# A change to a kernel

A Trainium2 kernel in Tile for eight cores. Each change is traced through the code before it is run; then its result is given, and at the end why.

## The inputs

From the reference program:

~~~python
kernel_name = 'mk_early_fusion_d1_tok_img768_r4_1ec06c'
~~~

The reference program's inputs, by name, type and shape, before any split over the cores:

~~~text
x: bfloat16 [32, 3, 224, 224]
txt: bfloat16 [32, 77, 192]
L0_tok_W: bfloat16 [192, 768]
L0_tok_b: bfloat16 [192]
L0_attn_qkv_w: bfloat16 [576, 192]
L0_attn_proj_w: bfloat16 [192, 192]
L0_attn_proj_b: bfloat16 [192]
L0_attn_rpe_w: bfloat16 [16, 8]
L0_ffn_w1: bfloat16 [512, 192, 16]
L0_ffn_w2: bfloat16 [192, 512, 16]
~~~

## The kernel

This version passes the check below. Parts that the changes do not touch are left out, as marked.

~~~python
import numpy as np
import ml_dtypes
import concourse.bass as bass
import concourse.tile as tile
from concourse import mybir
F32, BF16, F16 = mybir.dt.float32, mybir.dt.bfloat16, mybir.dt.float16
ALU = mybir.AluOpType
ACTF = mybir.ActivationFunctionType
SHARD = ("core_a", "core_b", "hbm")
NT = 1092
PADT = 1096
M23 = 12582912.0
ZS = 1.625 / 3.0
GROUP = [list(range(8))]
def input_shard_spec():
    return {
        "x": (SHARD, None, None, None),
        "txt": (SHARD, None, None),
        "L0_ffn_w1": (SHARD, None, None),
        "L0_ffn_w2": (SHARD, None, None),
    }
def _kclass(k):
    r = k % 3
    if r == 2:
        return "A", (k - 8) // 3
    if r == 0:
        return "B", (k - 9) // 3
    return "C", (k - 7) // 3
# ... lines 29 to 42 left out
    oh = np.zeros((2, 3, 16, 8, 256), np.float32)
# ... lines 44 to 48 left out
    mk = np.zeros((2, 3, 16, 8, 2, 16), np.float32)
# ... lines 50 to 70 left out
        np.eye(128, dtype=np.float16),
# ... lines 72 to 75 left out
def kernel(tc: tile.TileContext, ins: dict, outs: list) -> None:
    nc = tc.nc
    V, A, G, T = nc.vector, nc.scalar, nc.gpsimd, nc.tensor
# ... lines 79 to 89 left out
    with es:
        P = lambda **kw: es.enter_context(tc.tile_pool(**kw))
        ET = mybir.EngineType
        per = P(name="per", bufs=1)
        at = P(name="at", bufs=1)
        ps = P(name="ps", bufs=1, space=bass.MemoryType.PSUM)
        idb = per.tile([128, 256], BF16, name="idb")
        idh = per.tile([128, 128], F16, name="idh")
        cf = per.tile([128, 32], F32, name="cf")
        w1g = per.tile([128, 26, 8, 64], F16, name="w1g")
        wg2 = per.tile([128, 8, 68 * 24 + 48], F16, name="wg2")
        h = per.tile([128, 9, 192], F32, name="h")
        OT = per.tile([128, 3, PADT], BF16, name="OT")
        wp = per.tile([128, 3, 192], BF16, name="wp")
        st = per.tile([128, 9, 6], F32, name="st")
        mv = per.tile([128, 9, 2], F32, name="mv")
        rstd = per.tile([128, 9], F32, name="rstd")
        negc2 = per.tile([128, 192], F32, name="negc2")
        negc1 = per.tile([128, 4], F32, name="negc1")
        oh = at.tile([96, 8, 256], BF16, name="oh")
        mk = at.tile([96, 256], BF16, name="mk")
        qk = at.tile([128, 2, 3, PADT], BF16, name="qk")
        qT, kT = qk[:, 0], qk[:, 1]
        kS = at.tile([128, 3, 4, 32], BF16, name="kS")
        vv = at.tile([128, 4, 2, 12, 32], BF16, name="vv")
        vS = at.tile([128, 4, 12, 32], BF16, name="vS")
        onz = at.tile([128, 5, 32], BF16, name="onz")
        rz = at.tile([128, 4, 2, 3, 16], BF16, name="rz")
        PS = at.tile([128, 3, 4, 273], BF16, name="PS")
        ld_es = contextlib.ExitStack()
        ld = ld_es.enter_context(tc.tile_pool(name="ld", bufs=1))
        with tc.manual_schedule(engines={ET.PE, ET.DVE, ET.Activation}):
            U = ld.tile([128, 13312], F16, name="U")
# ... lines 123 to 125 left out
            jk = ld.tile([128, 512], BF16, name="jk")
            V.memset(jk[:], 0.0)
            pj = ps.tile([128, 512], F32, tag="m", name="pj")
            for i in range(12):
                T.matmul(pj[:], lhsT=jk[:, 0:128], rhs=jk[:], start=True, stop=True)
            for c in range(3):
                (nc.sync, nc.scalar, nc.sync)[c].dma_start(out=xp[:, c], in_=x[:, c].rearrange("b (m r) w -> b m (r w)", r=8))
            nc.gpsimd.dma_start(out=idb[:], in_=d_idb[:, :])
            wn0 = ld.tile([128, 768], BF16, name="wn0")
            wn1 = ld.tile([64, 768], BF16, name="wn1")
            nc.scalar.dma_start(out=wn0[:], in_=ins["L0_tok_W"][0:128, :])
            nc.sync.dma_start(out=wn1[:], in_=ins["L0_tok_W"][128:192, :])
            tb = ld.tile([128, 192], BF16, name="tb")
            nc.gpsimd.dma_start(out=tb[:], in_=ins["L0_tok_b"][None, :].to_broadcast([128, 192]))
            qkvn = ld.tile([96, 6, 192], BF16, name="qkvn")
            nc.sync.dma_start(out=qkvn[:], in_=ins["L0_attn_qkv_w"].rearrange("(t p) d -> p t d", p=96))
            nc.gpsimd.dma_start(out=cf[:], in_=d_cf[:, :])
            XT = ld.tile([128, 2, 3344], BF16, name="XT")
            for b in range(4):
                V.memset(XT[:, :, 819 * b + 588 : 819 * b + 819 if b < 3 else 3344], 0.0)
            Tt = ld.tile([128, 9, 192], BF16, name="Tt")
            G.tensor_copy(out=Tt[:], in_=tb[:].unsqueeze(1).to_broadcast([128, 9, 192]))
            w1n = ld.tile([64, 192, 16], BF16, name="w1n")
            w2n = ld.tile([96, 128, 16], BF16, name="w2n")
            Tv = Tt[:].rearrange("p (c s) f -> p c s f", s=3)
            for b in range(4):
                for c in range(3):
# ... lines 153 to 158 left out
                    if a0 % 3:
                        e0 = min(l1, a0 + 3 - a0 % 3)
                        segs.append((a0, e0))
                        a0 = e0
                    e1 = a0 + (l1 - a0) // 3 * 3
                    if e1 > a0:
                        segs.append((a0, e1))
                    if l1 > e1:
                        segs.append((e1, l1))
                    for s0, s1 in segs:
                        src = txt[b, s0 + 364 * c - 273 * b - 196 : s1 + 364 * c - 273 * b - 196, :]
# ... lines 170 to 176 left out
            wqa = ld.tile([128, 2, 12, 32], BF16, name="wqa")
            wqb = ld.tile([128, 2, 12, 32], BF16, name="wqb")
            wva = ld.tile([128, 192], BF16, name="wva")
            wvb = ld.tile([128, 192], BF16, name="wvb")
            xa = ld.tile([128, PADT], BF16, name="xa")
            xb = ld.tile([128, PADT], BF16, name="xb")
# ... lines 183 to 186 left out
            rp = ld.tile([128, 8], BF16, name="rp")
# ... lines 188 to 195 left out
            prn = ld.tile([96, 2, 192], BF16, name="prn")
            nc.sync.dma_start(out=prn[:], in_=ins["L0_attn_proj_w"].rearrange("(t p) d -> p t d", p=96))
            pb = ld.tile([96, 2, 1], BF16, name="pb")
            nc.sync.dma_start(out=pb[:], in_=ins["L0_attn_proj_b"].rearrange("(t p o) -> p t o", p=96, o=1))
            nc.sync.dma_start(out=idh[:], in_=d_idh[:, :])
            dr = ld.tile([128, 8], F32, name="dr")
            rp32 = ld.tile([128, 8], F32, name="rp32")
# ... lines 203 to 213 left out
            prp = ld.tile([96, 2, 12, 32], BF16, name="prp")
# ... lines 215 to 217 left out
            cm = ld.tile([128, 17], F16, name="cm")
# ... lines 219 to 221 left out
            def xcopy(c):
                V.tensor_copy(out=xc[:, c].rearrange("p w (i j) -> p w i j", i=8), in_=xp[:, c].rearrange("p (i w j) -> p w i j", i=8, j=16))
            def warm(n, tag="m"):
                pj = ps.tile([128, 512], F32, tag=tag, name="pj")
                for i in range(n):
                    T.matmul(pj[:], lhsT=jk[:, 0:128], rhs=jk[:], start=True, stop=True)
            def xtrans(c):
                for hf in range(2):
                    pt = ps.tile([128, 7, 4, 14, 2], BF16, tag=("on", "od", "lb", "m", "on", "od")[2 * c + hf], name="ptx")
# ... lines 231 to 240 left out
            wt = ld.tile([128, 6, 192], BF16, name="wt")
# ... lines 242 to 246 left out
            for q0 in (0, 3):
                pt = ps.tile([128, 3, 192], BF16, tag="S", bufs=2, name="ptw")
# ... lines 249 to 255 left out
            def embed(c, s):
                t = 3 * c + s
                ph = ps.tile([128, 192], F32, tag=("on", "od", "lb")[s], name="ph")
                for q in range(6):
                    e0 = 3 * (364 * c + s) + q // 2
                    T.matmul(ph[:], lhsT=XT[:, q % 2, e0 : e0 + 1144 : 9], rhs=wt[:, q, :], start=q == 0, stop=False)
                T.matmul(ph[:], lhsT=idb[:, 0:128], rhs=Tt[:, t, :], start=False, stop=True)
                return ph
            def stats(c, s, ph):
                t = 3 * c + s
                A.copy(out=h[0:122, t, :], in_=ph[0:122, :])
                V.bn_stats(out=st[0:122, t, :], in_=ph[0:122, :])
            def rst(c):
                for s in range(3):
                    V.bn_aggr(out=mv[0:122, 3 * c + s, :], in_=st[0:122, 3 * c + s, :])
                sl = slice(3 * c, 3 * c + 3)
                A.activation(out=rstd[0:122, sl], in_=mv[0:122, sl, 1], func=ACTF.Ln, bias=cf[0:122, 25:26])
                A.activation(out=rstd[0:122, sl], in_=rstd[0:122, sl], func=ACTF.Exp, scale=-0.5)
            def norm_dve(c):
                xs = ld.tile([128, 3, 192], BF16, tag="xs", bufs=2, name="xs")
                for s in range(3):
                    t = 3 * c + s
                    V.tensor_scalar(out=xs[0:122, s, :], in0=h[0:122, t, :], scalar1=mv[0:122, t, 0:1], scalar2=rstd[0:122, t : t + 1],
                                    op0=ALU.subtract, op1=ALU.mult)
                return xs
            def norm_T(c, xs):
                pab = ps.tile([128, 2, 3, 122], BF16, tag="m", name="pab")
                for s in range(3):
                    T.transpose(pab[:, 0, s, :], xs[0:122, s, 0:128], idb[0:122, 0:122])
                for s in range(3):
                    T.transpose(pab[0:64, 1, s, :], xs[0:122, s, 128:192], idb[0:122, 0:122])
                V.tensor_copy(out=xa[:, 364 * c : 364 * c + 366].rearrange("p (q s) -> p q s", s=3), in_=pab[:, 0].rearrange("p s q -> p q s"))
                A.copy(out=xb[0:64, 364 * c : 364 * c + 366].rearrange("p (q s) -> p q s", s=3), in_=pab[0:64, 1].rearrange("p s q -> p q s"))
            def qkproj(c):
                for g in range(3):
                    if g < 2:
                        pq_ = ps.tile([128, 2, 512], F32, tag="S", bufs=2, name="pq")
                        pq = [pq_[:, 0], pq_[:, 1]]
                    else:
                        pq = [ps.tile([128, 512], F32, tag=("on", "od")[i], name="pq%d" % i) for i in range(2)]
                    for w_, x_ in ((wqa, xa), (wqb, xb)):
                        for i in range(2):
                            T.matmul(pq[i][:, 0:364], lhsT=w_[:, i, 4 * g : 4 * g + 4, :].rearrange("p h d -> p (h d)"), rhs=x_[:, 364 * c : 364 * c + 364],
                                     start=w_ is wqa, stop=w_ is wqb)
                    dst = qk[:, :, g, 364 * c : 364 * c + 364]
                    A.copy(out=dst[:, 0], in_=pq[0][:, 0:364])
                    V.tensor_copy(out=dst[:, 1], in_=pq[1][:, 0:364])
            def vproj(b):
                pv = ps.tile([128, 2, 192], F32, tag="m", name="pv")
                for jt in range(2):
                    j0 = 273 * b + 17 + 128 * jt
                    T.matmul(pv[:, jt, :], lhsT=xa[:, j0 : j0 + 128], rhs=wva[:], start=True, stop=False)
                    T.matmul(pv[:, jt, :], lhsT=xb[:, j0 : j0 + 128], rhs=wvb[:], start=False, stop=True)
                V.tensor_copy(out=vv[:, b, 0, :, 0:16], in_=pv[:, 0, :].rearrange("p (h d) -> p h d", d=16))
                A.copy(out=vv[:, b, 1, :, 0:16], in_=pv[:, 1, :].rearrange("p (h d) -> p h d", d=16))
            def wqkvT():
                pa = ps.tile([128, 6, 96], BF16, tag="S", bufs=2, name="pqa")
                pb2 = ps.tile([64, 6, 96], BF16, tag="S", bufs=2, name="pqb")
# ... lines 314 to 318 left out
            def wqkvE(i, pp):
                dst, dv = ((wqa[:], wva[:]), (wqb[0:64], wvb[0:64]))[i]
                sv = pp[i][:].rearrange("p t o -> p (t o)")
                if i == 0:
                    A.mul(out=dst[:, 0, :, 0:16], in_=sv[:, 0:192].rearrange("p (h d) -> p h d", d=16), mul=0.25)
                else:
                    V.tensor_scalar(out=dst[:, 0, :, 0:16], in0=sv[:, 0:192].rearrange("p (h d) -> p h d", d=16), scalar1=0.25, scalar2=None, op0=ALU.mult)
                E = (A.copy, V.tensor_copy)[i]
                E(out=dst[:, 1, :, 0:16], in_=sv[:, 192:384].rearrange("p (h d) -> p h d", d=16))
                E(out=dv, in_=sv[:, 384:576])
            idp, idn = idb[:, 0:128], idb[:, 128:256]
            wc1 = ld.tile([128, 26, 64], F16, name="wc1")
            wc2 = ld.tile([128, 68 * 24 + 48], F16, name="wc2")
            def job_w1(q0, tag="m"):
                q1 = min(q0 + 7, 26)
                pt = ps.tile([128, 8, 64], F32, tag=tag, name="pw1")
                parts = []
                for q in range(q0, q1):
                    o = pt[:, q - q0, :]
                    parts += [(o, q, 0, 128)] if q < 17 else [(o[0:64], 2 * (q - 17), 128, 192), (o[64:128], 2 * (q - 17) + 1, 128, 192)]
                for (oo, k, d0, d1) in parts:
                    mm = []
                    if k < 16:
                        mm.append((k, idp))
                    if 1 <= k < 17:
                        mm.append((k - 1, idn))
                    if k == 17:
                        mm = [(0, idp), (0, idn)]
                    for i, (kk, idx) in enumerate(mm):
                        T.matmul(oo, lhsT=w1n[:, d0:d1, kk], rhs=idx[0:64, 0:64], start=i == 0, stop=i == len(mm) - 1)
                A.copy(out=wc1[:, q0:q1, :], in_=pt[:, 0 : q1 - q0, :])
            pp = wqkvT()
            warm(5)
            for s in range(3):
# ... lines 353 to 359 left out
            rst(1)
            wqkvE(0, pp)
            wqkvE(1, pp)
            job_w1(0, "lb")
            norm_T(0, xs0)
# ... lines 365 to 369 left out
            job_w1(7, "on")
# ... lines 371 to 373 left out
            job_w1(14, "lb")
            norm_T(2, xs2_)
            qkproj(1)
            job_w1(21, "lb")
            vproj(0)
            qkproj(2)
            pv = ps.tile([128, 192], F32, tag="on", name="pvs")
            for b in range(4):
                o = slice(32 * b, 32 * b + 32)
                T.matmul(pv[o, :], lhsT=xa[:, 273 * b : 273 * b + 32], rhs=wva[:], start=True, stop=False)
                T.matmul(pv[o, :], lhsT=xb[:, 273 * b : 273 * b + 32], rhs=wvb[:], start=False, stop=True)
            V.tensor_scalar(out=kS[:].rearrange("p g b t -> p b g t"), in0=kT[:, :, 0:NT].rearrange("p g (b t) -> p b g t", b=4)[:, :, :, 0:32],
                            scalar1=dr[:, 7:8], scalar2=None, op0=ALU.add)
            for b in range(4):
                if b % 2:
                    A.activation(out=vS[:, b, :, 0:16], in_=pv[:].rearrange("p (h d) -> p h d", d=16), func=ACTF.Copy, scale=cf[:, 26 + b : 27 + b])
                else:
                    V.tensor_scalar(out=vS[:, b, :, 0:16], in0=pv[:].rearrange("p (h d) -> p h d", d=16), scalar1=cf[:, 26 + b : 27 + b], scalar2=None, op0=ALU.mult)
        es.enter_context(tc.manual_schedule(engines={ET.PE}))
        def job_g1():
            with tc.collective(replica_groups=GROUP, shared_outs=[U[:]], sems=1) as cc:
                (s1,) = cc.sems
                cc.remote_dma_broadcast_einops(wg1, wc1[:].rearrange("p a b -> p (a b)"), remote_sem=s1, repeat="R p f -> S p R f")
                cc.wait_inc(s1, 16, acquire=[U[:]])
            for r in range(8):
                G.tensor_copy(out=w1g[:, :, r, :], in_=wg1[:, r].rearrange("p (q o) -> p q o", o=64))
        job_g1()
        def job_w2(k0):
            k1 = min(k0 + 5, 17)
            pt = ps.tile([128, 512], F32, tag="m", name="pw2")
            for k in range(k0, k1):
                o = pt[:, 96 * (k - k0) : 96 * (k - k0) + 96]
                mm = ([(k, idp)] if k < 16 else []) + ([(k - 1, idn)] if k > 0 else [])
                for i, (kk, idx) in enumerate(mm):
                    T.matmul(o, lhsT=w2n[:, :, kk], rhs=idx[0:96, 0:96], start=i == 0, stop=i == len(mm) - 1)
            A.copy(out=wc2[:, 96 * k0 : 96 * k1], in_=pt[:, 0 : 96 * (k1 - k0)])
        def job_pc2():
            pc2 = ps.tile([128, 96], F32, tag="m", name="pc2")
            for k in range(17):
                T.matmul(pc2[:], lhsT=cm[:, k : k + 1].to_broadcast([128, 128]), rhs=wc2[:, 96 * k : 96 * k + 96], start=k == 0, stop=k == 16)
            sc2 = ld.tile([128, 24], F32, name="sc2")
            V.tensor_reduce(out=sc2[:], in_=pc2[:].rearrange("p (t o) -> p o t", t=4), axis=mybir.AxisListType.X, op=ALU.add)
            V.tensor_copy(out=wc2[:, 68 * 24 : 69 * 24], in_=sc2[:])
            V.tensor_sub(out=wc2[:, 69 * 24 :], in0=sc2[:], in1=wc2[:, 68 * 24 : 69 * 24])
# ... lines 418 to 422 left out
        def job_wp():
            pw = ps.tile([128, 3, 192], BF16, tag="m", name="pwp")
            for g in range(3):
                for t in range(2):
                    T.transpose(pw[:, g, 96 * t : 96 * t + 96], prp[:, t, 4 * g : 4 * g + 4, :].rearrange("p h d -> p (h d)"), idb[0:96, 0:96])
            A.copy(out=wp[:], in_=pw[:])
        def s_pair(hp):
            return ps.tile([128, 2, 512], F32, tag="S", bufs=2, name="S%d" % hp)
        def skips(g):
            for hp in range(2):
                S = s_pair(hp)
                for b in range(4):
                    o = slice(32 * b, 32 * b + 32)
                    for i in range(2):
                        hh = 2 * hp + i
                        r = slice(32 * hh, 32 * hh + 32)
                        T.matmul(S[o, i, 0:17], lhsT=kT[r, g, 273 * b : 273 * b + 32], rhs=qT[r, g, 273 * b : 273 * b + 17], start=True, stop=True)
                        T.matmul(S[o, i, 17:273], lhsT=kS[r, g, b, :], rhs=qT[r, g, 273 * b + 17 : 273 * b + 273], start=True, stop=True)
                A.activation(out=PS[:, g, 2 * hp : 2 * hp + 2], in_=S[:, :, 0:273], func=ACTF.Exp)
        def lookup(b, g, D, h2):
            lb = ps.tile([96, 2, 256], F32, tag="lb", name="lb")
            for hh in range(2):
                T.matmul(lb[:, hh, :], lhsT=rz[:, 2 * h2 + hh].rearrange("p a m x -> p (a m x)"),
                         rhs=qT[:, g, 273 * b + 17 : 273 * b + 273], start=True, stop=True)
            V.tensor_mul(out=D[:, 2 * h2 : 2 * h2 + 2, :], in0=lb[:], in1=mk[:].unsqueeze(1).to_broadcast([96, 2, 256]))
        def new_D():
            return at.tile([96, 4, 256], BF16, tag="D", bufs=2, name="D")
        def scores(b, g, D, nxt, fill):
            Ps = []
            Dn = None
            for jt in range(2):
                Sx = [s_pair(0), s_pair(1)]
                j0 = 273 * b + 17 + 128 * jt
                for hh in range(4):
                    r = slice(32 * hh, 32 * hh + 32)
                    T.matmul(Sx[hh // 2][:, hh % 2, 0:273], lhsT=kT[r, g, j0 : j0 + 128], rhs=qT[r, g, 273 * b : 273 * b + 273],
                             start=True, stop=False, skip_group_check=True)
                pr = range(0, 6) if jt == 0 else range(2, 8)
                for hh in range(4):
                    for p in pr:
                        T.matmul(Sx[hh // 2][:, hh % 2, 17 + 32 * p : 49 + 32 * p], lhsT=oh[:, p, 128 * jt : 128 * jt + 128],
                                 rhs=D[:, hh, 32 * p : 32 * p + 32], start=False, stop=(p == pr[-1]), skip_group_check=True)
                    if hh % 2:
                        Pt = at.tile([128, 2, 273], BF16, tag="P", bufs=8, name="P")
                        A.activation(out=Pt[:], in_=Sx[hh // 2][:, :, 0:273], func=ACTF.Exp)
                        Ps.append(Pt)
                if nxt is not None:
                    if Dn is None:
                        Dn = new_D()
                    lookup(*nxt, Dn, jt)
                fill[jt]()
            return Ps, Dn
        def values(b, g, Ps):
            On = ps.tile([128, 512], F32, tag="on", name="On")
            Od = ps.tile([128, 512], F32, tag="od", name="Od")
            for nd, O in ((1, Od), (0, On)):
                for jt in range(3):
                    for hh in range(4):
                        hd = 4 * g + hh
                        if jt < 2:
                            l = vv[:, b, jt, hd, :] if nd == 0 else onz[:, 4, :]
                            rr = Ps[2 * jt + hh // 2][:, hh % 2, :]
                        else:
                            l = vS[:, b, hd, :] if nd == 0 else onz[:, b, :]
                            rr = PS[:, g, hh, :]
                        T.matmul(O[32 * hh : 32 * hh + 32, 0:273], lhsT=l, rhs=rr, start=jt == 0, stop=jt == 2)
            lnd = at.tile([128, 273], F32, tag="lnd", bufs=2, name="lnd")
            A.activation(out=lnd[:], in_=Od[:, 0:273], func=ACTF.Ln)
            rec = at.tile([128, 273], F32, tag="rec", bufs=2, name="rec")
            A.activation(out=rec[:], in_=lnd[:], func=ACTF.Exp, scale=-1.0)
            V.tensor_mul(out=OT[:, g, 273 * b : 273 * b + 273], in0=On[:, 0:273], in1=rec[:])
        def chain(z, W, wP, wQ, pool, tagp, E):
            ys = []
            for i in (1, 0):
                w = wP() if i == 0 else wQ
                def tl(nm):
                    t_ = pool.tile([128, 1464], F16, tag="ch" + nm, name="ch" + nm)
                    return t_[:, 0:W]
                n_ = tl("n")
                V.tensor_scalar(out=n_, in0=w, scalar1=M23, scalar2=M23, op0=ALU.add, op1=ALU.subtract)
                d = tl("d")
                V.tensor_sub(out=d, in0=w, in1=n_)
                d9 = tl("d9")
                A.activation(out=d9, in_=d, func=ACTF.Square, scale=3.0)
                cl = tl("cl")
                V.tensor_scalar(out=cl, in0=d, scalar1=-1 / 6, scalar2=1 / 6, op0=ALU.max, op1=ALU.min)
                V.tensor_sub(out=cl, in0=d, in1=cl)
                s2 = tl("s2")
                A.activation(out=s2, in_=cl, func=ACTF.Square, scale=float(np.sqrt(13.5)))
                V.tensor_scalar(out=d9, in0=d9, scalar1=-1.0, scalar2=2.25, op0=ALU.mult, op1=ALU.add)
                V.tensor_mul(out=d, in0=d, in1=d9)
                V.tensor_add(out=d, in0=d, in1=n_)
                E.tensor_mul(out=cl, in0=cl, in1=s2)
                y = pool.tile([128, W], F16, tag=tagp + "y%d" % i, bufs=2 if tagp == "c1" else 1, name=tagp + "y%d" % i)
                V.tensor_add(out=y[:], in0=d, in1=cl)
                ys.insert(0, y)
                if i == 1:
                    y3 = pool.tile([128, 1464], F16, tag="y3", name="y3")[:, 0:W]
                    A.mul(out=y3, in_=z, mul=3.0)
                    G.tensor_sub(out=y3, in0=y3, in1=y[:])
            yR = pool.tile([128, W], F16, tag=tagp + "yr", bufs=2 if tagp == "c1" else 1, name=tagp + "yr")
            V.tensor_sub(out=yR[:], in0=y3, in1=ys[0][:])
            return ys[0], ys[1], yR
        def proj(c, s):
            t = 3 * c + s
            p_ = ps.tile([128, 192], F32, tag="m", name="pr")
            for g in range(3):
                T.matmul(p_[0:122, :], lhsT=OT[:, g, 364 * c + s : 364 * c + s + 364 : 3], rhs=wp[:, g, :], start=g == 0, stop=g == 2)
            V.tensor_add(out=h[0:122, t, :], in0=h[0:122, t, :], in1=p_[0:122, :])
            V.bn_stats(out=st[0:122, t, :], in_=h[0:122, t, :])
            V.bn_aggr(out=mv[0:122, t, :], in_=st[0:122, t, :])
        def ln2(c):
            sl = slice(3 * c, 3 * c + 3)
            A.activation(out=rstd[0:122, sl], in_=mv[0:122, sl, 1], func=ACTF.Ln, bias=cf[0:122, 25:26])
            A.activation(out=rstd[0:122, sl], in_=rstd[0:122, sl], func=ACTF.Exp, scale=-0.5, bias=cf[0:122, 24:25])
            xs = F_("xs2", [128, 3, 256], F16, bufs=2)
            for s in range(3):
                t = 3 * c + s
                V.tensor_scalar(out=xs[0:122, s, 0:192], in0=h[0:122, t, :], scalar1=mv[0:122, t, 0:1], scalar2=rstd[0:122, t : t + 1],
                                op0=ALU.subtract, op1=ALU.mult)
            V.tensor_copy(out=xs[0:122, :, 192:256], in_=xs[0:122, :, 128:192])
            for s in range(3):
                G.tensor_add(out=h[0:122, 3 * c + s, :], in0=h[0:122, 3 * c + s, :], in1=negc2[0:122, :])
            return xs
        def ln2T(c, xs):
            pz = ps.tile([128, 2, 3, 122], F16, tag="m", name="pz")
            for s in range(3):
                T.transpose(pz[:, 0, s, :], xs[0:122, s, 0:128], idh[0:122, 0:122])
                T.transpose(pz[:, 1, s, :], xs[0:122, s, 128:256], idh[0:122, 0:122])
            z1 = F_("z1", [128, 2, 368], F16, bufs=3)
            G.memset(z1[:, :, 366:368], -4.5)
            V.tensor_scalar(out=z1[:, :, 0:366], in0=pz[:].rearrange("p a s q -> p a (s q)"), scalar1=-4.5, scalar2=4.5, op0=ALU.max, op1=ALU.min)
            return z1
        def chain1(z1, E=V):
            wP = ff.tile([128, 2, 368], F16, tag="wP1", name="wP1")
            wQ = ff.tile([128, 2, 368], F16, tag="wQ1", name="wQ1")
            V.tensor_scalar(out=wP[:, 0, :], in0=z1[:, 0, :], scalar1=-1 / 3, scalar2=None, op0=ALU.add)
            V.tensor_scalar(out=wP[:, 1, :], in0=z1[:, 1, :], scalar1=cf[:, 22:23], scalar2=None, op0=ALU.add)
            V.tensor_copy(out=wQ[:, 0, :], in_=z1[:, 0, :])
            V.tensor_scalar(out=wQ[:, 1, :], in0=z1[:, 1, :], scalar1=cf[:, 23:24], scalar2=None, op0=ALU.add)
            fl = lambda t_: t_[:].rearrange("p a n -> p (a n)")
            yP, yQ, yR = chain(fl(z1), 736, lambda: fl(wP), fl(wQ), ff, "c1", E)
            return yP, yQ, yR
        def mm1(c, ys, hooks={}):
            yP, yQ, yR = ys
            slot = {0: yP, 2: yQ, 1: yR}
            p1 = [s_pair(0), s_pair(1)]
            z2 = ff.tile([128, 4, 366], F16, tag="z2", bufs=2, name="z2")
            order = [q for r in (2, 0, 1) for q in range(26) if (q if q < 17 else 2 * (q - 17)) % 3 == r]
            for qi, q in enumerate(order):
                F1 = ff.tile([128, 368], F16, tag="F1", bufs=12, name="F1")
                if q < 17:
                    n_ = _kclass(q)[1]
                    V.tensor_scalar(out=F1[:], in0=slot[q % 3][:, 0:368], scalar1=n_ - 0.5, scalar2=n_ + 0.5, op0=ALU.max, op1=ALU.min)
                else:
                    kk = q - 17
                    V.tensor_scalar(out=F1[:], in0=slot[(2 * kk) % 3][:, 368:736], scalar1=cf[:, 4 + kk : 5 + kk], scalar2=cf[:, 13 + kk : 14 + kk],
                                    op0=ALU.max, op1=ALU.min)
                for ot in range(4):
                    T.matmul(p1[ot // 2][:, ot % 2, 0:367], lhsT=w1g[:, q, 2 * ot : 2 * ot + 2, :].rearrange("p r o -> p (r o)"), rhs=F1[:, 0:367],
                             start=qi == 0, stop=qi == 25)
                if qi in hooks:
                    hooks[qi]()
            for ot in range(4):
                pp = p1[ot // 2][:, ot % 2, :]
                if c == 0:
                    A.mul(out=negc1[:, ot : ot + 1], in_=pp[:, 366:367], mul=-ZS)
                A.activation(out=z2[:, ot, :], in_=pp[:, 0:366], func=ACTF.Identity, scale=ZS, bias=negc1[:, ot : ot + 1])
            return z2
        def chain2(z2, E=V):
            z2f = z2[:].rearrange("p a n -> p (a n)")
            V.tensor_scalar(out=z2f, in0=z2f, scalar1=-4.5, scalar2=4.5, op0=ALU.max, op1=ALU.min)
            def wBf():
                wB = ff.tile([128, 1464], F16, tag="wB", name="wB")
                A.activation(out=wB[:], in_=z2f, func=ACTF.Identity, bias=cf[:, 30:31])
                return wB[:]
            yP, yQ, yR = chain(z2f, 1464, wBf, z2f, ff, "c2", E)
            return yP, yQ, yR
        def store(c, sl, obv, ev):
            n = sl.stop - sl.start
            with tc.collective(replica_groups=GROUP, shared_outs=[ev], sems=1) as cc:
                (s1,) = cc.sems
                cc.remote_dma_broadcast_einops(ev, obv.rearrange("p s f -> p (s f)"), remote_sem=s1, repeat="R p f -> S p R f")
                cc.wait_inc(s1, 16, acquire=[ev])
            ov = out.rearrange("(r b) t f -> r (b t) f", r=8)[:, 364 * c : 364 * c + 364, :]
            if n == 3:
                nc.sync.dma_start(out=ov[:, 0:363, :].rearrange("r (p s) f -> p r (s f)", s=3), in_=ev[0:121])
                nc.sync.dma_start(out=ov[:, 363:364, :].rearrange("r o f -> o r f"), in_=ev[121:122, :, 0:192])
            else:
                np_ = 122 if sl.start == 0 else 121
                nc.sync.dma_start(out=ov[:, sl.start : sl.start + 3 * np_ - 2 : 3, :].rearrange("r p f -> p r f"), in_=ev[0:np_])
        def atslots():
            r = [qk[:].rearrange("p a g t -> p (a g t)").bitcast(F16)[:, 1464 * i : 1464 * i + 1464] for i in range(4)]
            r += [vv[:].rearrange("p a g t e -> p (a g t e)").bitcast(F16)[:, 1464 * i : 1464 * i + 1464] for i in range(2)]
            return r + [PS[:].rearrange("p a g t -> p (a g t)").bitcast(F16)[:, 1464 * i : 1464 * i + 1464] for i in range(2)]
        def mm2(c, ys):
            yP, yQ, yR = ys
            slot = {0: yP, 2: yQ, 1: yR}
            po = [ps.tile([128, 192], F32, tag=("on", "od", "lb")[s], name="po%d" % s) for s in range(3)]
            order = [k for r in (2, 0, 1) for k in range(17) if k % 3 == r]
            slots = atslots()
            for ki, k in enumerate(order):
                n_ = _kclass(k)[1]
                if ki < 8:
                    F2 = slots[ki]
                else:
                    F2 = ff.tile([128, 1464], F16, tag="F2", bufs=5, name="F2")[:]
                V.tensor_scalar(out=F2, in0=slot[k % 3][:], scalar1=n_ - 0.5, scalar2=n_ + 0.5, op0=ALU.max, op1=ALU.min)
                for dt in range(4):
                    kc = 4 * k + dt
                    for s in range(3):
                        T.matmul(po[s][0:122, :], lhsT=F2[:, 366 * dt + 122 * s : 366 * dt + 122 * s + 122], rhs=wg2[:, :, 24 * kc : 24 * kc + 24],
                                 start=(ki == 0 and dt == 0), stop=(ki == 16 and dt == 3))
            ob = ff.tile([128, 3, 192], BF16, tag="ob", name="ob")
            for s in range(3):
                V.tensor_add(out=ob[0:122, s, :], in0=po[s][0:122, :], in1=h[0:122, 3 * c + s, :])
            ev = ff.tile([128, 8, 576], BF16, tag="ev", name="ev")
            store(c, slice(0, 3), ob[0:122], ev[0:122])
        def mm2_last(c, ys):
            yP, yQ, yR = ys
            slot = {0: yP, 2: yQ, 1: yR}
            fls = [w1g[:].rearrange("p q r o -> p (q r o)")[:, 1464 * i : 1464 * i + 1464] for i in range(9)] + atslots()
            order = [k for r in (2, 0, 1) for k in range(17) if k % 3 == r]
            F2 = {}
            for i, k in enumerate(order):
                n_ = _kclass(k)[1]
                F2[k] = fls[i]
                V.tensor_scalar(out=F2[k], in0=slot[k % 3][:], scalar1=n_ - 0.5, scalar2=n_ + 0.5, op0=ALU.max, op1=ALU.min)
            ob = ff.tile([128, 3, 192], BF16, tag="ob", name="ob")
            ev = ff.tile([128, 3, 8, 192], BF16, tag="ev", name="evl")
            for s in range(3):
                po = ps.tile([128, 192], F32, tag=("on", "od", "lb")[s], name="po%d" % s)
                for ki, k in enumerate(order):
                    for dt in range(4):
                        kc = 4 * k + dt
                        T.matmul(po[0:122, :], lhsT=F2[k][:, 366 * dt + 122 * s : 366 * dt + 122 * s + 122], rhs=wg2[:, :, 24 * kc : 24 * kc + 24],
                                 start=(ki == 0 and dt == 0), stop=(ki == 16 and dt == 3))
                V.tensor_add(out=ob[0:122, s, :], in0=po[0:122, :], in1=h[0:122, 3 * c + s, :])
                store(c, slice(s, s + 1), ob[0:122, s : s + 1], ev[0:122, s])
        ffb = []
        F_ = lambda nm, shp, dt, bufs=1: ffb[0].tile(shp, dt, tag=nm, bufs=bufs, name=nm)
        units = [(b, g) for b in range(4) for g in range(3)]
        xs2, z1s = {}, {}
        def J_ln(c):
            xs2[c] = ln2(c)
        def J_lnT(c):
            z1s[c] = ln2T(c, xs2[c])
        jobs = [lambda: job_w2(0), lambda: job_w2(5), lambda: job_w2(10), lambda: job_w2(15), lambda: vproj(1), job_pc2,
                None, job_wp, lambda: vproj(2), None, None, lambda: vproj(3), None,
                lambda: proj(0, 0), lambda: proj(0, 1), lambda: (proj(0, 2), J_ln(0)), None, lambda: (J_lnT(0), Y(0)), None,
                lambda: proj(1, 0), lambda: proj(1, 1), lambda: (proj(1, 2), J_ln(1)), None, lambda: (J_lnT(1), Y(1))]
        late = []
        def Y(c):
            late.append(c)
        pend = [None]
        def unit(i):
            def f0():
                if pend[0] is not None:
                    values(*pend[0])
                if jobs[2 * i]:
                    jobs[2 * i]()
            def f1():
                if jobs[2 * i + 1]:
                    jobs[2 * i + 1]()
            Ps, Dn = scores(*units[i], Ds[0], units[i + 1] if i < 11 else None, (f0, f1))
            Ds[0] = Dn
            pend[0] = (*units[i], Ps)
        Ds = [new_D()]
        lookup(*units[0], Ds[0], 0)
        lookup(*units[0], Ds[0], 1)
        skips(0)
        skips(1)
        skips(2)
        for i in range(12):
            if i == 6:
                ld_es.close()
                ffb.append(P(name="ff", bufs=1))
            unit(i)
        values(*pend[0])
        ff = ffb[0]
        ya = chain1(z1s[0], G)
        yb = chain1(z1s[1], G)
        za = mm1(0, ya, {6: lambda: proj(2, 0), 9: lambda: proj(2, 1), 12: lambda: (proj(2, 2), J_ln(2)), 19: lambda: J_lnT(2)})
        zb = mm1(1, yb)
        y2 = chain2(za)
        mm2(0, y2)
        yc = chain1(z1s[2], G)
        zc = mm1(2, yc)
        y2 = chain2(zb, G)
        mm2(1, y2)
# ... lines 713 to 715 left out
~~~

## The check

Each version is built for the chip and then run in the instruction-level simulator with its race detector on. The run must end, and the outputs must be finite and agree with the reference within bounds. A version can fail by a data race, a semaphore race, a deadlock, NaN or inf, wrong values, a read of memory that it has not written, or a refusal by the build. The simulator fills memory that was never written with NaN and refuses most reads of bytes that still belong to an earlier tile. Tile gives a tile its slot at its first write; tiles of one tag take their slots in the order in which the code first writes them, while other ready work may be reordered; a deadlock over slots is found when the kernel is built.

## Change 1, to the kernel above

~~~diff
--- before.py
+++ after.py
@@ -115,7 +115,13 @@
         vS = at.tile([128, 4, 12, 32], BF16, name="vS")
         onz = at.tile([128, 5, 32], BF16, name="onz")
         rz = at.tile([128, 4, 2, 3, 16], BF16, name="rz")
-        PS = at.tile([128, 3, 4, 273], BF16, name="PS")
+        PS = at.tile([128, 3, 4, 409], BF16, name="PS")
+        XT = at.tile([128, 2, 3344], BF16, name="XT")
+        Pbig = at.tile([128, 8, 2, 512], BF16, name="Pbig")
+        XTf = XT[:].rearrange("p a n -> p (a n)")
+        Ds = [XTf[0:96, 2048 * i : 2048 * i + 2048].rearrange("p (h i q) -> p h i q", h=4, i=2) for i in range(2)]
+        lnd = XTf[:, 4096:5120].bitcast(F32)
+        rec = XTf[:, 5120:6144].bitcast(F32)
         ld_es = contextlib.ExitStack()
         ld = ld_es.enter_context(tc.tile_pool(name="ld", bufs=1))
         with tc.manual_schedule(engines={ET.PE, ET.DVE, ET.Activation}):
@@ -140,7 +146,6 @@
             qkvn = ld.tile([96, 6, 192], BF16, name="qkvn")
             nc.sync.dma_start(out=qkvn[:], in_=ins["L0_attn_qkv_w"].rearrange("(t p) d -> p t d", p=96))
             nc.gpsimd.dma_start(out=cf[:], in_=d_cf[:, :])
-            XT = ld.tile([128, 2, 3344], BF16, name="XT")
             for b in range(4):
                 V.memset(XT[:, :, 819 * b + 588 : 819 * b + 819 if b < 3 else 3344], 0.0)
             Tt = ld.tile([128, 9, 192], BF16, name="Tt")
@@ -360,21 +365,17 @@
             rst(1)
             wqkvE(0, pp)
             wqkvE(1, pp)
-            job_w1(0, "lb")
             norm_T(0, xs0)
             ph2 = [embed(2, s) for s in range(3)]
             xs1 = norm_dve(1)
             for s in range(3):
                 stats(2, s, ph2[s])
             rst(2)
-            job_w1(7, "on")
             norm_T(1, xs1)
             xs2_ = norm_dve(2)
             qkproj(0)
-            job_w1(14, "lb")
             norm_T(2, xs2_)
             qkproj(1)
-            job_w1(21, "lb")
             vproj(0)
             qkproj(2)
             pv = ps.tile([128, 192], F32, tag="on", name="pvs")
@@ -397,7 +398,6 @@
                 cc.wait_inc(s1, 16, acquire=[U[:]])
             for r in range(8):
                 G.tensor_copy(out=w1g[:, :, r, :], in_=wg1[:, r].rearrange("p (q o) -> p q o", o=64))
-        job_g1()
         def job_w2(k0):
             k1 = min(k0 + 5, 17)
             pt = ps.tile([128, 512], F32, tag="m", name="pw2")
@@ -428,69 +428,93 @@
             A.copy(out=wp[:], in_=pw[:])
         def s_pair(hp):
             return ps.tile([128, 2, 512], F32, tag="S", bufs=2, name="S%d" % hp)
+        grid = lambda t_, g, p: t_[:, g, 546 * p : 546 * p + 546].rearrange("k (i t) -> k i t", i=2)
         def skips(g):
             for hp in range(2):
                 S = s_pair(hp)
                 for b in range(4):
                     o = slice(32 * b, 32 * b + 32)
+                    t0 = 273 * b
                     for i in range(2):
-                        hh = 2 * hp + i
-                        r = slice(32 * hh, 32 * hh + 32)
-                        T.matmul(S[o, i, 0:17], lhsT=kT[r, g, 273 * b : 273 * b + 32], rhs=qT[r, g, 273 * b : 273 * b + 17], start=True, stop=True)
-                        T.matmul(S[o, i, 17:273], lhsT=kS[r, g, b, :], rhs=qT[r, g, 273 * b + 17 : 273 * b + 273], start=True, stop=True)
-                A.activation(out=PS[:, g, 2 * hp : 2 * hp + 2], in_=S[:, :, 0:273], func=ACTF.Exp)
-        def lookup(b, g, D, h2):
+                        r = slice(64 * hp + 32 * i, 64 * hp + 32 * i + 32)
+                        T.matmul(S[o, i, 0:256], lhsT=kS[r, g, b, :], rhs=qT[r, g, t0 + 17 : t0 + 273], start=True, stop=True)
+                        T.matmul(S[o, i, 392:409], lhsT=kT[r, g, t0 : t0 + 32], rhs=qT[r, g, t0 : t0 + 17], start=True, stop=True)
+                for b in range(4):
+                    t0 = 273 * b
+                    for jt in range(2):
+                        c0 = 256 + 17 * (2 * b + jt)
+                        for i in range(2):
+                            r = slice(64 * hp + 32 * i, 64 * hp + 32 * i + 32)
+                            T.matmul(S[:, i, c0 : c0 + 17], lhsT=kT[r, g, t0 + 17 + 128 * jt : t0 + 145 + 128 * jt], rhs=qT[r, g, t0 : t0 + 17],
+                                     start=True, stop=True)
+                A.activation(out=PS[:, g, 2 * hp : 2 * hp + 2, :], in_=S[:, :, 0:409], func=ACTF.Exp)
+        def sq(g):
+            O = ps.tile([128, 2, 4, 17], F32, tag="m", name="Osq")
+            for nd in range(2):
+                for b in range(4):
+                    for jt in range(3):
+                        for hh in range(4):
+                            hd = 4 * g + hh
+                            if jt < 2:
+                                l = vv[:, b, jt, hd, :] if nd == 0 else onz[:, 4, :]
+                                c0 = 256 + 17 * (2 * b + jt)
+                            else:
+                                l = vS[:, b, hd, :] if nd == 0 else onz[:, b, :]
+                                c0 = 392
+                            T.matmul(O[32 * hh : 32 * hh + 32, nd, b, :], lhsT=l, rhs=PS[:, g, hh, c0 : c0 + 17], start=jt == 0, stop=jt == 2)
+            sl = at.tile([128, 68], F32, tag="sl", name="sl")
+            A.activation(out=sl[:], in_=O[:, 1].rearrange("p b t -> p (b t)"), func=ACTF.Ln)
+            A.activation(out=sl[:], in_=sl[:], func=ACTF.Exp, scale=-1.0)
+            V.tensor_mul(out=OT[:, g, 0:NT].rearrange("p (b t) -> p b t", b=4)[:, :, 0:17], in0=O[:, 0], in1=sl[:].rearrange("p (b t) -> p b t", b=4))
+        def lookup(p, g, D, hh):
             lb = ps.tile([96, 2, 256], F32, tag="lb", name="lb")
-            for hh in range(2):
-                T.matmul(lb[:, hh, :], lhsT=rz[:, 2 * h2 + hh].rearrange("p a m x -> p (a m x)"),
-                         rhs=qT[:, g, 273 * b + 17 : 273 * b + 273], start=True, stop=True)
-            V.tensor_mul(out=D[:, 2 * h2 : 2 * h2 + 2, :], in0=lb[:], in1=mk[:].unsqueeze(1).to_broadcast([96, 2, 256]))
-        def new_D():
-            return at.tile([96, 4, 256], BF16, tag="D", bufs=2, name="D")
-        def scores(b, g, D, nxt, fill):
-            Ps = []
-            Dn = None
+            T.matmul(lb[:], lhsT=rz[:, hh].rearrange("p a m x -> p (a m x)"), rhs=grid(qT, g, p)[:, :, 17:273], start=True, stop=True)
+            V.tensor_mul(out=D[:, hh], in0=lb[:], in1=mk[:].unsqueeze(1).to_broadcast([96, 2, 256]))
+        def scores(n, p, g, nxt, fill):
+            D = Ds[n % 2]
             for jt in range(2):
                 Sx = [s_pair(0), s_pair(1)]
-                j0 = 273 * b + 17 + 128 * jt
-                for hh in range(4):
-                    r = slice(32 * hh, 32 * hh + 32)
-                    T.matmul(Sx[hh // 2][:, hh % 2, 0:273], lhsT=kT[r, g, j0 : j0 + 128], rhs=qT[r, g, 273 * b : 273 * b + 273],
-                             start=True, stop=False, skip_group_check=True)
+                for i in range(2):
+                    t0 = 273 * (2 * p + i)
+                    for hh in range(4):
+                        r = slice(32 * hh, 32 * hh + 32)
+                        T.matmul(Sx[hh // 2][:, hh % 2, 256 * i : 256 * i + 256], lhsT=kT[r, g, t0 + 17 + 128 * jt : t0 + 145 + 128 * jt],
+                                 rhs=qT[r, g, t0 + 17 : t0 + 273], start=i == 0, stop=False, skip_group_check=True)
                 pr = range(0, 6) if jt == 0 else range(2, 8)
                 for hh in range(4):
-                    for p in pr:
-                        T.matmul(Sx[hh // 2][:, hh % 2, 17 + 32 * p : 49 + 32 * p], lhsT=oh[:, p, 128 * jt : 128 * jt + 128],
-                                 rhs=D[:, hh, 32 * p : 32 * p + 32], start=False, stop=(p == pr[-1]), skip_group_check=True)
+                    Sh = Sx[hh // 2][:, hh % 2, :].rearrange("p (i q) -> p i q", i=2)
+                    for w in pr:
+                        T.matmul(Sh[:, :, 32 * w : 32 * w + 32], lhsT=oh[:, w, 128 * jt : 128 * jt + 128],
+                                 rhs=D[:, hh, :, 32 * w : 32 * w + 32], start=False, stop=(w == pr[-1]), skip_group_check=True)
                     if hh % 2:
-                        Pt = at.tile([128, 2, 273], BF16, tag="P", bufs=8, name="P")
-                        A.activation(out=Pt[:], in_=Sx[hh // 2][:, :, 0:273], func=ACTF.Exp)
-                        Ps.append(Pt)
+                        A.activation(out=Pbig[:, (4 * n + 2 * jt + hh // 2) % 8], in_=Sx[hh // 2][:], func=ACTF.Exp)
                 if nxt is not None:
-                    if Dn is None:
-                        Dn = new_D()
-                    lookup(*nxt, Dn, jt)
+                    lookup(*nxt, Ds[1 - n % 2], 2 * jt)
                 fill[jt]()
-            return Ps, Dn
-        def values(b, g, Ps):
+                if nxt is not None:
+                    lookup(*nxt, Ds[1 - n % 2], 2 * jt + 1)
+        def values(n, p, g):
             On = ps.tile([128, 512], F32, tag="on", name="On")
             Od = ps.tile([128, 512], F32, tag="od", name="Od")
-            for nd, O in ((1, Od), (0, On)):
+            Pt = lambda jt, hh: Pbig[:, (4 * n + 2 * jt + hh // 2) % 8, hh % 2, :]
+            for jt in range(2):
+                for hh in range(4):
+                    T.matmul(Od[32 * hh : 32 * hh + 32, :], lhsT=onz[:, 4, :], rhs=Pt(jt, hh), start=jt == 0, stop=False, skip_group_check=True)
+            for i in range(2):
+                for hh in range(4):
+                    T.matmul(Od[32 * hh : 32 * hh + 32, 256 * i : 256 * i + 256], lhsT=onz[:, 2 * p + i, :], rhs=PS[:, g, hh, 0:256],
+                             start=False, stop=True, skip_group_check=True)
+            for i in range(2):
+                b = 2 * p + i
+                o = slice(256 * i, 256 * i + 256)
                 for jt in range(3):
                     for hh in range(4):
                         hd = 4 * g + hh
-                        if jt < 2:
-                            l = vv[:, b, jt, hd, :] if nd == 0 else onz[:, 4, :]
-                            rr = Ps[2 * jt + hh // 2][:, hh % 2, :]
-                        else:
-                            l = vS[:, b, hd, :] if nd == 0 else onz[:, b, :]
-                            rr = PS[:, g, hh, :]
-                        T.matmul(O[32 * hh : 32 * hh + 32, 0:273], lhsT=l, rhs=rr, start=jt == 0, stop=jt == 2)
-            lnd = at.tile([128, 273], F32, tag="lnd", bufs=2, name="lnd")
-            A.activation(out=lnd[:], in_=Od[:, 0:273], func=ACTF.Ln)
-            rec = at.tile([128, 273], F32, tag="rec", bufs=2, name="rec")
-            A.activation(out=rec[:], in_=lnd[:], func=ACTF.Exp, scale=-1.0)
-            V.tensor_mul(out=OT[:, g, 273 * b : 273 * b + 273], in0=On[:, 0:273], in1=rec[:])
+                        T.matmul(On[32 * hh : 32 * hh + 32, o], lhsT=vv[:, b, jt, hd, :] if jt < 2 else vS[:, b, hd, :],
+                                 rhs=Pt(jt, hh)[:, o] if jt < 2 else PS[:, g, hh, 0:256], start=(i == 0 and jt == 0), stop=jt == 2, skip_group_check=True)
+            A.activation(out=lnd, in_=Od[:], func=ACTF.Ln)
+            A.activation(out=rec, in_=lnd, func=ACTF.Exp, scale=-1.0)
+            V.tensor_mul(out=grid(OT, g, p)[:, :, 17:273], in0=On[:].rearrange("p (i q) -> p i q", i=2), in1=rec.rearrange("p (i q) -> p i q", i=2))
         def chain(z, W, wP, wQ, pool, tagp, E):
             ys = []
             for i in (1, 0):
@@ -570,7 +594,7 @@
             z2 = ff.tile([128, 4, 366], F16, tag="z2", bufs=2, name="z2")
             order = [q for r in (2, 0, 1) for q in range(26) if (q if q < 17 else 2 * (q - 17)) % 3 == r]
             for qi, q in enumerate(order):
-                F1 = ff.tile([128, 368], F16, tag="F1", bufs=12, name="F1")
+                F1 = ff.tile([128, 368], F16, tag="F1", bufs=11, name="F1")
                 if q < 17:
                     n_ = _kclass(q)[1]
                     V.tensor_scalar(out=F1[:], in0=slot[q % 3][:, 0:368], scalar1=n_ - 0.5, scalar2=n_ + 0.5, op0=ALU.max, op1=ALU.min)
@@ -585,6 +609,10 @@
                     hooks[qi]()
             for ot in range(4):
                 pp = p1[ot // 2][:, ot % 2, :]
+                if c == 0 and ot >= 2:
+                    V.tensor_scalar(out=negc1[:, ot : ot + 1], in0=pp[:, 366:367], scalar1=-ZS, scalar2=None, op0=ALU.mult)
+                    V.tensor_scalar(out=z2[:, ot, :], in0=pp[:, 0:366], scalar1=ZS, scalar2=negc1[:, ot : ot + 1], op0=ALU.mult, op1=ALU.add)
+                    continue
                 if c == 0:
                     A.mul(out=negc1[:, ot : ot + 1], in_=pp[:, 366:367], mul=-ZS)
                 A.activation(out=z2[:, ot, :], in_=pp[:, 0:366], func=ACTF.Identity, scale=ZS, bias=negc1[:, ot : ot + 1])
@@ -611,22 +639,22 @@
             else:
                 np_ = 122 if sl.start == 0 else 121
                 nc.sync.dma_start(out=ov[:, sl.start : sl.start + 3 * np_ - 2 : 3, :].rearrange("r p f -> p r f"), in_=ev[0:np_])
-        def atslots():
-            r = [qk[:].rearrange("p a g t -> p (a g t)").bitcast(F16)[:, 1464 * i : 1464 * i + 1464] for i in range(4)]
-            r += [vv[:].rearrange("p a g t e -> p (a g t e)").bitcast(F16)[:, 1464 * i : 1464 * i + 1464] for i in range(2)]
-            return r + [PS[:].rearrange("p a g t -> p (a g t)").bitcast(F16)[:, 1464 * i : 1464 * i + 1464] for i in range(2)]
+        def cuts(v, n):
+            return [(v if v.dtype == F16 else v.bitcast(F16))[:, 1464 * i : 1464 * i + 1464] for i in range(n)]
+        atslots = cuts(qk[:].rearrange("p a g t -> p (a g t)"), 4) + cuts(vv[:].rearrange("p a g t e -> p (a g t e)"), 2) \
+            + cuts(PS[:].rearrange("p a g t -> p (a g t)"), 3) + cuts(Pbig[:].rearrange("p a b q -> p (a b q)"), 5) + cuts(XTf, 4)
+        rot = [0]
+        def slot_():
+            rot[0] += 1
+            return atslots[rot[0] % 18]
         def mm2(c, ys):
             yP, yQ, yR = ys
             slot = {0: yP, 2: yQ, 1: yR}
             po = [ps.tile([128, 192], F32, tag=("on", "od", "lb")[s], name="po%d" % s) for s in range(3)]
             order = [k for r in (2, 0, 1) for k in range(17) if k % 3 == r]
-            slots = atslots()
             for ki, k in enumerate(order):
                 n_ = _kclass(k)[1]
-                if ki < 8:
-                    F2 = slots[ki]
-                else:
-                    F2 = ff.tile([128, 1464], F16, tag="F2", bufs=5, name="F2")[:]
+                F2 = slot_()
                 V.tensor_scalar(out=F2, in0=slot[k % 3][:], scalar1=n_ - 0.5, scalar2=n_ + 0.5, op0=ALU.max, op1=ALU.min)
                 for dt in range(4):
                     kc = 4 * k + dt
@@ -641,7 +669,7 @@
         def mm2_last(c, ys):
             yP, yQ, yR = ys
             slot = {0: yP, 2: yQ, 1: yR}
-            fls = [w1g[:].rearrange("p q r o -> p (q r o)")[:, 1464 * i : 1464 * i + 1464] for i in range(9)] + atslots()
+            fls = cuts(w1g[:].rearrange("p q r o -> p (q r o)"), 9) + [slot_() for i in range(8)]
             order = [k for r in (2, 0, 1) for k in range(17) if k % 3 == r]
             F2 = {}
             for i, k in enumerate(order):
@@ -659,50 +687,51 @@
                                  start=(ki == 0 and dt == 0), stop=(ki == 16 and dt == 3))
                 V.tensor_add(out=ob[0:122, s, :], in0=po[0:122, :], in1=h[0:122, 3 * c + s, :])
                 store(c, slice(s, s + 1), ob[0:122, s : s + 1], ev[0:122, s])
+        F_ = lambda nm, shp, dt, bufs=1: ffb[0].tile(shp, dt, tag=nm, bufs=bufs, name=nm)
         ffb = []
         F_ = lambda nm, shp, dt, bufs=1: ffb[0].tile(shp, dt, tag=nm, bufs=bufs, name=nm)
-        units = [(b, g) for b in range(4) for g in range(3)]
+        units = [(p, g) for p in range(2) for g in range(3)]
         xs2, z1s = {}, {}
         def J_ln(c):
             xs2[c] = ln2(c)
         def J_lnT(c):
             z1s[c] = ln2T(c, xs2[c])
-        jobs = [lambda: job_w2(0), lambda: job_w2(5), lambda: job_w2(10), lambda: job_w2(15), lambda: vproj(1), job_pc2,
-                None, job_wp, lambda: vproj(2), None, None, lambda: vproj(3), None,
-                lambda: proj(0, 0), lambda: proj(0, 1), lambda: (proj(0, 2), J_ln(0)), None, lambda: (J_lnT(0), Y(0)), None,
-                lambda: proj(1, 0), lambda: proj(1, 1), lambda: (proj(1, 2), J_ln(1)), None, lambda: (J_lnT(1), Y(1))]
-        late = []
-        def Y(c):
-            late.append(c)
+        J = [[lambda: vproj(1), lambda: vproj(2), lambda: vproj(3)], [lambda: sq(0), lambda: job_w2(0)],
+             [lambda: job_w2(5), lambda: job_w2(10)], [lambda: job_w2(15), job_pc2],
+             [job_wp, lambda: sq(1)], [lambda: sq(2)],
+             [], [lambda: proj(0, 0)], [lambda: proj(0, 1)], [lambda: (proj(0, 2), J_ln(0))], [], [lambda: J_lnT(0)]]
         pend = [None]
-        def unit(i):
-            def f0():
-                if pend[0] is not None:
+        def unit(n):
+            def fill(jt):
+                if jt == 0 and pend[0] is not None:
                     values(*pend[0])
-                if jobs[2 * i]:
-                    jobs[2 * i]()
-            def f1():
-                if jobs[2 * i + 1]:
-                    jobs[2 * i + 1]()
-            Ps, Dn = scores(*units[i], Ds[0], units[i + 1] if i < 11 else None, (f0, f1))
-            Ds[0] = Dn
-            pend[0] = (*units[i], Ps)
-        Ds = [new_D()]
+                for j in J[2 * n + jt]:
+                    j()
+            scores(n, *units[n], units[n + 1] if n < 5 else None, (lambda: fill(0), lambda: fill(1)))
+            pend[0] = (n, *units[n])
+        skips(0)
         lookup(*units[0], Ds[0], 0)
+        job_w1(0)
         lookup(*units[0], Ds[0], 1)
-        skips(0)
+        job_w1(7)
+        lookup(*units[0], Ds[0], 2)
         skips(1)
+        lookup(*units[0], Ds[0], 3)
+        job_w1(14)
         skips(2)
-        for i in range(12):
-            if i == 6:
+        job_w1(21)
+        job_g1()
+        for n in range(6):
+            if n == 3:
                 ld_es.close()
                 ffb.append(P(name="ff", bufs=1))
-            unit(i)
+            unit(n)
         values(*pend[0])
         ff = ffb[0]
         ya = chain1(z1s[0], G)
-        yb = chain1(z1s[1], G)
-        za = mm1(0, ya, {6: lambda: proj(2, 0), 9: lambda: proj(2, 1), 12: lambda: (proj(2, 2), J_ln(2)), 19: lambda: J_lnT(2)})
+        za = mm1(0, ya, {2: lambda: proj(1, 0), 5: lambda: proj(1, 1), 8: lambda: (proj(1, 2), J_ln(1)), 12: lambda: J_lnT(1),
+                         13: lambda: proj(2, 0), 16: lambda: proj(2, 1), 19: lambda: (proj(2, 2), J_ln(2)), 24: lambda: J_lnT(2)})
+        yb = chain1(z1s[1])
         zb = mm1(1, yb)
         y2 = chain2(za)
         mm2(0, y2)
~~~

### Trace

1. The hunks in order.
 - Allocation: `PS` grows to [128,3,4,409]. `XT` moves from `ld` to `at`. `Pbig` [128,8,2,512] is new. `Ds`, `lnd` and `rec` are views of `XTf`.
 - The four `job_w1` calls leave the first scheduled block and lose tags "lb"/"on"; `job_g1()` moves after them.
 - `skips`, `lookup`, `scores` and `values` are rewritten for pairs of batches; `sq` is new (tag "m", new `sl`); tags D, P, lnd and rec go.
 - F1 `bufs` goes 12 to 11. `mm1` evacuates `ot>=2` of c=0 on Vector.
 - `atslots` becomes 18 rotating cuts; tag F2 goes; `mm2_last` takes 8 of them.
 - Units fall to 6; the job table, `Y`/`late`, hooks and the place of `yb` change.

2. Space, per partition. `per`: 512+256+128+26624+26880+6912+6576+1152+216+72+36+768+16 = 70148. `at`: 4096+512+13152+768+6144+3072+320+768+9816+13376+16384+272 = 68680. Together 138828. The Trainium skill puts about 208 KiB (212992 B) at a kernel's disposal, leaving 74164. `ff`: z1 4416, xs2 3072, wP1/wQ1 2944, five chain scratch tiles 14640, c1 y0/y1/yr 8832, y3 2928, z2 5856, F1 11×736 = 8096, wB 2928, c2 outputs 8784, ob 1152, ev 9216: 72864. Padding to 32 B adds a few hundred bytes, so roughly 1 KB remains. Printed `ld` tiles sum to about 69.1 KB without XT, about 5 KB under; small tiles on omitted lines are not countable. Both fit on what is printed.

3. Are the view sizes right? XTf has 6688 elements. Ds take 0:2048 and 2048:4096, and 4·2·256 = 2048 matches. lnd is 4096:5120 and rec 5120:6144, each 512 F32 at 4-byte offsets. The views are disjoint. XT's last reader is `embed(2, ·)` on PE, before any lookup in program order, and the Vector writes into Ds go to the same tile, so the write-after-read is tracked. `Ds[0]` rows 0:96 are fully written by lookups hh 0,1,2,3 before unit 0.

4. `skips`: is every byte that Exp reads written? `S[:, :, 0:409]`: for b=0..3, rows 32b get 0:256 and 392:409. The second loop puts c0 = 256+17(2b+jt): 256, 273, …, 375, ending at 392. All rows and 409 columns are covered. Every group is one matmul, so a later `start=True` clearing written bits destroys no sum: data stays. Bank i only receives row tile 64hp+32i within a pair, so two row tiles do not mix in one bank here.

5. `scores`: bank hh receives i=0 with `start=True` over columns 0:256, then i=1 with `start=False` over 256:512. Does the second accumulate stale data? The Trainium skill states that `first_mm` clears the whole 2 KiB bank over the written quadrants, here all four, and that a clear bit means overwrite. Columns 256:512 are thus overwritten. The window matmuls then add: `Sh[:, :, 32w:32w+32]` is [128,2,32], rhs `D[:, hh, :, ...]` is [96,2,32], lhsT [96,128]; w=0..5 for jt 0, 2..7 for jt 1. The 17 offset is gone because the small queries moved into PS. Shapes and columns agree.

6. Is Pbig overwritten before use? The index is (4n+2jt+hh//2)%8. Unit 0 writes 0–3, unit 1 writes 4,5 at jt 0, then `values(0)` reads 0–3, then 6,7. Unit 2 writes 0,1 after `values(0)` in program order. Unit 5 writes 4–7 and the final `values` reads 4–7. Ds: unit n reads `Ds[n%2]` while lookups write `Ds[1-n%2]`, whose last reader was unit n-1. All four hh are filled by 2·jt and 2·jt+1. The rotation holds.

7. `values` accumulation. Od: per quadrant hh, jt 0 starts over 512 columns, jt 1 adds, then the PS halves add. On: i=0, jt=0 starts on 0:256; i=1, jt=0 has no start, finds its columns' bits clear and overwrites; the i=0 half is finished and is not cleared again. No second start occurs in the bank. PS 0:256 carries batch b in rows 32b; the `cf`-scaled vS[:, b] and onz[:, b] select rows through omitted constants, as the previous formula used them. The multiply takes one PSUM input with rec in SBUF, [128,2,256] on all sides.

8. `sq`: O is 2·4·17·4 = 544 B, one bank. For each (nd,b), jt 0..2 finish before the next start in that quadrant. PS column blocks match step 4 (256+17(2b+jt), and 392). `vv` for b=1..3 comes from J[0], before `sq(0)` in J[1]. Does anything leave OT holes? `sq` writes t 0:17 of all four batches and `values` 17:273 of the pair. Pads 1092+ are set on lines left out; no new read reaches further.

9. Order of readers of OT. `proj(0,s)` sits at J[7..9]; its columns reach 365, so it needs pair 0 only. `values(2)` runs in unit 3, jt 0, and `sq(2)` in J[5]: both earlier. `proj(1)` and `proj(2)` are mm1 hooks, after `values(5)`. J_lnT(1) at 12 precedes `yb = chain1(z1s[1])`, and J_lnT(2) at 24 precedes `yc`. `J_ln(0)` is in n=4, after `ffb.append` at n=3. Does anything need `ld` after the close? `job_wp` is J[4] (n=2), `vproj` J[0], w2/pc2 by J[3]: all before. No printed line reads `late`.

10. PSUM slots: S is two tiles of 2 banks, plus m, on, od and lb: 8 banks. Can the tags cross-block? `job_w1(…)` uses m, lookups lb, skips S; each tile's evacuation precedes the next in program order. In unit 1 the lookup, fill, lookup order uses lb twice, and no fill uses lb. In mm1 the hooks use m only while S is held. No cycle appears.

11. `job_w1` 0, 7, 14, 21 write q 0:26 of wc1 before `job_g1` broadcasts it. U's readers stay earlier, and `w1g` is first read in mm1.

12. `mm1` change: Vector reads p1[1] banks, Scalar p1[0] banks, so no shared bank. negc1 columns 2,3 are written before being read as scalar2 (F32 pointer), and later c reads all four. The arithmetic matches ZS·pp − ZS·pp[366].

13. Cuts: 4·1464 = 5856 ≤ 6576; 2928 ≤ 3072; 4392 ≤ 4908; 7320 ≤ 8192; 5856 ≤ 6688; total 18 = modulus. A reused cut waits for its PE readers through the tile. In `mm2_last` rot runs 35–42, eight distinct slots; w1g gives 9·1464 = 13176 ≤ 13312. `F_` is defined twice with equal text.

14. Weighing: the riskiest new access is the `start=False` second half in `scores` and On; `start=i==0` together with the whole-bank clear closes it. The tightest count is `ff`, with about 1 KB to spare. The omitted lines remain a small doubt. The forecast is that the version passes.

Verdict before the run: it passes the check (chance of passing: 82 in 100).

### Result

The version passed the check.

## Why change 1 passed

A near version read memory that it had not written, or went out of bounds:

~~~text
concourse.bass_interp.WorkerFailure: Worker process crashed during simulation: 1 (exit code 1), 2 (exit code 1), 3 (exit code 1), 4 (exit code 1), 5 (exit code 1), 6 (exit code 1), 7 (exit code 1), 8 (exit code 1)
Worker 1 raised RuntimeError: Attempt to read data for sbuf tensor vv_121 (id: 23) accessed memory that's partially uninitialized
(The other workers' errors are in this exception's `raised`, and on stderr.)
~~~

From that version to this one:

~~~diff
--- before.py
+++ after.py
@@ -480,5 +480,5 @@
                         r = slice(32 * hh, 32 * hh + 32)
                         T.matmul(Sx[hh // 2][:, hh % 2, 256 * i : 256 * i + 256], lhsT=kT[r, g, t0 + 17 + 128 * jt : t0 + 145 + 128 * jt],
-                                 rhs=qT[r, g, t0 + 17 : t0 + 273], start=True, stop=False, skip_group_check=True)
+                                 rhs=qT[r, g, t0 + 17 : t0 + 273], start=i == 0, stop=False, skip_group_check=True)
                 pr = range(0, 6) if jt == 0 else range(2, 8)
                 for hh in range(4):
@@ -512,5 +512,5 @@
                         hd = 4 * g + hh
                         T.matmul(On[32 * hh : 32 * hh + 32, o], lhsT=vv[:, b, jt, hd, :] if jt < 2 else vS[:, b, hd, :],
-                                 rhs=Pt(jt, hh)[:, o] if jt < 2 else PS[:, g, hh, 0:256], start=jt == 0, stop=jt == 2, skip_group_check=True)
+                                 rhs=Pt(jt, hh)[:, o] if jt < 2 else PS[:, g, hh, 0:256], start=(i == 0 and jt == 0), stop=jt == 2, skip_group_check=True)
             A.activation(out=lnd, in_=Od[:], func=ACTF.Ln)
             A.activation(out=rec, in_=lnd, func=ACTF.Exp, scale=-1.0)
@@ -697,7 +697,7 @@
         def J_lnT(c):
             z1s[c] = ln2T(c, xs2[c])
-        J = [[lambda: vproj(1), lambda: job_w2(0)], [lambda: job_w2(5), lambda: sq(0)],
-             [lambda: job_w2(10), lambda: job_w2(15)], [lambda: sq(1), job_pc2],
-             [job_wp, lambda: sq(2)], [lambda: vproj(2), lambda: vproj(3)],
+        J = [[lambda: vproj(1), lambda: vproj(2), lambda: vproj(3)], [lambda: sq(0), lambda: job_w2(0)],
+             [lambda: job_w2(5), lambda: job_w2(10)], [lambda: job_w2(15), job_pc2],
+             [job_wp, lambda: sq(1)], [lambda: sq(2)],
              [], [lambda: proj(0, 0)], [lambda: proj(0, 1)], [lambda: (proj(0, 2), J_ln(0))], [], [lambda: J_lnT(0)]]
         pend = [None]
~~~

The place where the near version broke is the move of small-query values into `sq`. The old `values(b, g, Ps)` read one batch's `vv[:, b]`; `sq(g)` loops `for b in range(4)`, so its first call needs all four batches. `vproj(0)` runs in the first scheduled block. The other three run in the first row of `J`, `[lambda: vproj(1), lambda: vproj(2), lambda: vproj(3)]`, and `sq(0)` opens the second row. The code order therefore puts every `vproj` write ahead of the first whole-`vv` read, and Tile orders the engines from that.

The near version had `sq(0)` in the second row but `lambda: vproj(2), lambda: vproj(3)` only in the sixth. At `sq(0)`, columns 0:16 of each head in `vv[:, 2]` and `vv[:, 3]` had no writer yet. The simulator reported `vv_121` as "partially uninitialized"; the message names no instruction, but the matmul in `sq` with `l = vv[:, b, jt, hd, :]` is the only printed read of those two batches ahead of their `vproj` calls. The two `start=` hunks of the repair do not touch this message. By the Trainium skill's PSUM rule, `start=True` at `i = 1` in `scores` would have cleared the bits of the first half, so the window matmuls would overwrite its scores instead of adding; in `On` the first half was already finished. The deciding rule, that a read needs an earlier write, comes from the check and the message; the order comes from the code. Tile derives dependencies from the order written and cannot wait for a write traced later.

Pair values alone would not have shown this early: `values` for `p = 0` needs only batches 0 and 1.

The trace in hindsight. The forecast was right. For the reported fault, step 8 decided it: "`vv` for b=1..3 comes from J[0], before `sq(0)` in J[1]", exactly the order the near version lacked. The final weighing named the `start=False` halves as the riskiest access and did not return to `vv`, though it was already closed; the near version's `start=True` in `scores` shows that this concern was sound too, and step 5 had answered it. The run settles step 2's doubt about uncounted `ld` tiles and the narrow `ff` margin (74164 − 72864 = 1300 B before padding): the build fitted. Step 7's row selection by omitted constants and step 8's OT pads rested on left-out lines; the passing run bears both out in the simulator. Nothing here ran on a chip.

To carry over. When work for one batch is regrouped into a function that loops over all batches, check that every batch's producer stands earlier in the job table than that function's first call.
